# A change to a kernel

A Trainium2 kernel in raw Bass for eight cores. Each change is traced through the code before it is run; then its result is given, and at the end why.

## The inputs

From the reference program:

~~~python
kernel_name = 'mk_prb_d1_jaxref_4096_2be50a'
def setup_inputs(seed: int = 0):
    np.random.seed(seed)
    _w = jnp.asarray
    def _L0_attn_setup():
        import jax, jax.numpy as jnp
        import numpy as np
        IN_FEATURES = 4096
        OUT_FEATURES = 4096
        WEIGHT_SPARSITY = 0.9
        key = jax.random.key(seed)
        kx, kw, km, kb = jax.random.split(key, 4)
        x = jax.random.normal(kx, (4, 2048, IN_FEATURES), dtype=jnp.float32)
        dense_w = jax.random.normal(kw, (OUT_FEATURES, IN_FEATURES), dtype=jnp.float32)
        mask = jax.random.uniform(km, (OUT_FEATURES, IN_FEATURES)) >= WEIGHT_SPARSITY
        weight = dense_w * mask.astype(jnp.float32)
        bias = jax.random.uniform(kb, (OUT_FEATURES,), dtype=jnp.float32)
        return {'x': x, 'weight': weight, 'bias': bias}
    _L0_attn_in = _L0_attn_setup()
    def _L0_ffn_setup():
        import jax, jax.numpy as jnp
        import numpy as np
        B, S, D, I = (4, 2048, 4096, 11008)
        def _dequant_matmul(x, w_int8, scale):
            w = w_int8.astype(x.dtype)
            return jnp.einsum('bsd,od->bso', x, w) * scale
        key = jax.random.key(seed)
        ks = jax.random.split(key, 7)
        x = jax.random.normal(ks[0], (B, S, D), dtype=jnp.float32)
        gate_w = jax.random.randint(ks[1], (I, D), -127, 128, dtype=jnp.int32)
        up_w = jax.random.randint(ks[2], (I, D), -127, 128, dtype=jnp.int32)
        down_w = jax.random.randint(ks[3], (D, I), -127, 128, dtype=jnp.int32)
        gate_s = jax.random.uniform(ks[4], (1,), dtype=jnp.float32) * 0.01 + 0.001
        up_s = jax.random.uniform(ks[5], (1,), dtype=jnp.float32) * 0.01 + 0.001
        down_s = jax.random.uniform(ks[6], (1,), dtype=jnp.float32) * 0.01 + 0.001
        return {'x': x, 'gate_w': gate_w, 'gate_s': gate_s, 'up_w': up_w, 'up_s': up_s, 'down_w': down_w, 'down_s': down_s}
    _L0_ffn_in = _L0_ffn_setup()
    _d = {
        "L0_attn_x": _L0_attn_in["x"],
        "L0_attn_weight": _L0_attn_in["weight"],
        "L0_attn_bias": _L0_attn_in["bias"],
        "L0_ffn_gate_w": _L0_ffn_in["gate_w"],
        "L0_ffn_gate_s": _L0_ffn_in["gate_s"],
        "L0_ffn_up_w": _L0_ffn_in["up_w"],
        "L0_ffn_up_s": _L0_ffn_in["up_s"],
        "L0_ffn_down_w": _L0_ffn_in["down_w"],
        "L0_ffn_down_s": _L0_ffn_in["down_s"],
    }
    _x0 = _d["L0_attn_x"]
    _d["L0_attn_x"] = jax.random.normal(jax.random.fold_in(jax.random.key(seed), 1), (4, 2048, 4096), dtype=_x0.dtype)
    del _x0
    return _d
~~~

## The kernel

This version passes the check below.

~~~python
import numpy as np
import concourse.bass as bass
import concourse.mybir as mybir
from concourse.bass_utils import run_bass_kernel_spmd
from contextlib import ExitStack
F32 = mybir.dt.float32
F16 = mybir.dt.float16
BF16 = mybir.dt.bfloat16
I32 = mybir.dt.int32
AF = mybir.ActivationFunctionType
ALU = mybir.AluOpType
NCORES = 8
NTOK = 1024
HT = 512
D = 4096
DI = 11008
KT = 32
KH = 16
JT = 86
JH = 43
DTP = 16
EPS = 1e-5
HSCALE = 2.0 ** -27
SGMIN = 1e-30
KC = [15, 14, 14]
KC0 = [0, 15, 29]
NGU = 2 * JH
U_DN = NGU + DTP
NU = U_DN + len(KC) * DTP
ORDER = ("P1", "P5", "P6", "P2", "P7", "P3", "P4")
FIRST = [(0, "P1"), (0, "P2"), (0, "P5"), (1, "P1"), (1, "P2"), (1, "P5"), (0, "P3"), (0, "P6"),
         (0, "P7"), (1, "P3"), (1, "P6"), (0, "P4"), (1, "P7"), (1, "P4")]
MM_ORDER = FIRST + [(u, p) for u in range(2, NU) for p in ORDER]
MM = {x: n + 1 for n, x in enumerate(MM_ORDER)}
SM = {(u, p): 4 * u + n + 1 for u in range(NU) for n, p in enumerate(("S1", "S3", "S2", "S4"))}
CP_FIRST = [(0, "z1"), (0, "y1"), (1, "z1"), (1, "y1"), (0, "z2"), (1, "z2")]
CP = {x: n + 1 for n, x in enumerate(
    CP_FIRST + [(u, p) for u in range(2, NGU) for p in ("z1", "y1", "z2")])}
AD_FIRST = [(0, "11"), (1, "11"), (0, "22"), (0, "12"), (1, "22"), (1, "12")]
AD = {x: n + 1 for n, x in enumerate(
    AD_FIRST + [(u, p) for u in range(2, NGU) for p in ("11", "22", "12")])}
SI = {(j, p): 4 * j + n + 1 for j in range(JH) for n, p in enumerate(("11", "22", "12", "21"))}
HB = {(j, p): 4 * j + n + 1 for j in range(JH) for n, p in enumerate(("11", "22", "12", "21"))}
EV = {(u, p): 7 * (u - NGU) + n + 1 for u in range(NGU, NU) for n, p in enumerate(ORDER)}
def kcount(u):
    return KH if u < U_DN else KC[(u - U_DN) // DTP]
def build_program():
    nc = bass.Bass("TRN2", target_bir_lowering=False)
    xf = nc.dram_tensor("xf", [D, NTOK], F32, kind="ExternalInput").ap()
    wt = nc.dram_tensor("wt", [KT, 128, KT, 128], F32, kind="ExternalInput").ap()
    gp = nc.dram_tensor("gp", [JT, 128, KT, 128], I32, kind="ExternalInput").ap()
    up = nc.dram_tensor("up", [JT, 128, KT, 128], I32, kind="ExternalInput").ap()
    dw = nc.dram_tensor("dw", [DTP, 2, 128, 2, JH, 128], I32, kind="ExternalInput").ap()
    bs = nc.dram_tensor("bs", [128, KT], F32, kind="ExternalInput").ap()
    scl = nc.dram_tensor("scl", [128, 3], F32, kind="ExternalInput").ap()
    yt = nc.dram_tensor("yt", [D, NTOK], F32, kind="ExternalOutput").ap()
    yac = nc.dram_tensor("yac", [D, NTOK], F32, kind="Internal").ap()
    hfd = nc.dram_tensor("hfd", [7, 128, JH * HT], F16, kind="Internal").ap()
    es = ExitStack()
    sb = lambda name, shape, dt: es.enter_context(nc.sbuf_tensor(name, shape, dt))
    sem = lambda name: es.enter_context(nc.semaphore(name))
    xform = sb("xform", [128, 7 * KH * HT], F16)
    wraw = sb("wraw", [128, 2 * 2 * KT * 128], F16)
    wsum = sb("wsum", [128, 3 * KH * 128], F16)
    sil = sb("sil", [128, 4 * HT], F32)
    zs = sb("zs", [128, 3 * HT], F32)
    hf = sb("hf", [128, 2 * 7 * HT], F16)
    acc = sb("acc", [128, 2 * 4 * HT], F32)
    mr = sb("mr", [128, 4 * HT], F16)
    bias_sb = sb("bias_sb", [128, KT], F32)
    scl_sb = sb("scl_sb", [128, 16], F32)
    ones = sb("ones", [128, 128], F16)
    eps_sb = sb("eps_sb", [128, 1], F32)
    bank = [es.enter_context(nc.psum_tensor("ps%d" % i, [128, HT], F32)) for i in range(8)]
    sqb = hf[:, :].bitcast(BF16)
    s_cst = sem("s_cst")
    s_x = [sem("s_x%d" % i) for i in range(16)]
    s_top = [sem("s_top0"), sem("s_top1")]
    s_bot = [sem("s_bot0"), sem("s_bot1")]
    s_hst = [sem("s_hst0"), sem("s_hst1")]
    s_hld = [sem("s_hld%d" % i) for i in range(7)]
    s_ald = [sem("s_ald0"), sem("s_ald1")]
    s_ast = [sem("s_ast0"), sem("s_ast1")]
    s_one = sem("s_one")
    s_sq = sem("s_sq")
    s_stat = sem("s_stat")
    s_row = sem("s_row")
    s_ln = sem("s_ln")
    s_r = sem("s_r")
    s_xc = sem("s_xc")
    s_xf = sem("s_xf")
    s_scl = sem("s_scl")
    s_mm = sem("s_mm")
    s_sum = sem("s_sum")
    s_cp = sem("s_cp")
    s_silu = sem("s_silu")
    s_add = sem("s_add")
    s_h = sem("s_h")
    s_form = sem("s_form")
    s_ev = sem("s_ev")
    def quad(u, t, h, n):
        o = (((u % 2) * 2 + t) * 2 + h) * KH * 128
        return wraw[:, o:o + n * 128]
    def quad_k(u, t, h, k):
        o = (((u % 2) * 2 + t) * 2 + h) * KH * 128 + k * 128
        return wraw[:, o:o + 128]
    def wsm(i, n):
        return wsum[:, i * KH * 128:i * KH * 128 + n * 128]
    def wsm_k(i, k):
        return wsum[:, (i * KH + k) * 128:(i * KH + k + 1) * 128]
    def xg(f, k0, n):
        return xform[:, (f * KH + k0) * HT:(f * KH + k0 + n) * HT]
    def zb(u):
        return bank[(u % 2) * 3][:, :]
    def yb(u):
        return bank[(u % 2) * 3 + 1][:, :]
    def wb(u):
        return bank[(u % 2) * 3 + 2][:, :]
    def silt(i):
        return sil[:, i * HT:(i + 1) * HT]
    def zst(u, i):
        return (acc if u % 2 else zs)[:, i * HT:(i + 1) * HT]
    F1, F2, F3, F4, F5, F6, F7 = range(7)
    XQ = [(F1, 0), (F2, 1), (F4, 0), (F3, 1)]
    with es, nc.Block() as blk:
        @blk.sync
        def _(sy):
            sy.dma_start(bias_sb[:, :], bs).then_inc(s_cst, 16)
            sy.dma_start(scl_sb[:, 0:3], scl).then_inc(s_cst, 16)
            for j in range(JH):
                sy.wait_ge(s_form, 4 * (j + 1))
                sl = (j % 2) * 7 * HT
                sy.dma_start(
                    hfd[:, :, j * HT:(j + 1) * HT].rearrange("f p n -> p f n"),
                    hf[:, sl:sl + 7 * HT].rearrange("p (f n) -> p f n", f=7),
                ).then_inc(s_hst[j % 2], 16)
            sy.wait_ge(s_hst[0], 16 * ((JH + 1) // 2))
            sy.wait_ge(s_hst[1], 16 * (JH // 2))
            for c in range(len(KC)):
                ul = U_DN + c * DTP - 1
                k0, kc = KC0[c], KC[c]
                for f, p in ((F1, "P1"), (F5, "P5"), (F6, "P6"), (F2, "P2"), (F7, "P7"), (F3, "P3"), (F4, "P4")):
                    sy.wait_ge(s_mm, MM[ul, p])
                    sy.dma_start(xg(f, 0, kc), hfd[f, :, k0 * HT:(k0 + kc) * HT]).then_inc(s_hld[f], 16)
        @blk.gpsimd
        def _(g):
            def x_load(qi, gq):
                f, kh = XQ[qi]
                th = qi // 2
                r0 = (kh * KH + gq * 4) * 128
                g.dma_start(
                    xg(f, gq * 4, 4).rearrange("p (k n) -> p k n", k=4),
                    xf[r0:r0 + 512, th * HT:(th + 1) * HT].rearrange("(k p) n -> p k n", p=128),
                ).then_inc(s_x[qi * 4 + gq], 16)
            def w_load(u, t):
                o = ((u % 2) * 2 + t) * KT * 128
                dst = wraw[:, o:o + KT * 128]
                if u < NGU:
                    src = (gp, up)[u % 2][u // 2 + JH * t].rearrange("p k m -> p (k m)")
                elif u < U_DN:
                    src = wt[u - NGU + DTP * t].rearrange("p k m -> p (k m)")
                else:
                    c, d = divmod(u - U_DN, DTP)
                    src = dw[d, t][:, :, KC0[c]:KC0[c] + KC[c], :].rearrange("p h k m -> p h (k m)")
                    dst = dst.rearrange("p (h q) -> p h q", h=2)[:, :, 0:KC[c] * 128]
                g.dma_start(dst, src).then_inc((s_top, s_bot)[t][u % 2], 16)
            for gq in range(4):
                x_load(0, gq)
                x_load(1, gq)
            w_load(0, 0)
            for gq in range(4):
                x_load(2, gq)
                x_load(3, gq)
            w_load(0, 1)
            w_load(1, 0)
            w_load(1, 1)
            for u in range(2, NU):
                g.wait_ge(s_mm, MM[u - 2, "P2"])
                g.wait_ge(s_sum, SM[u - 2, "S4"])
                w_load(u, 0)
                g.wait_ge(s_mm, MM[u - 2, "P4"])
                w_load(u, 1)
        @blk.tensor
        def _(t):
            t.wait_ge(s_one, 1)
            for n in range(16):
                th, gq, kh = n // 8, n % 8 // 2, n % 2
                f = XQ[2 * th + kh][0]
                bx, bq = (bank[6], bank[7]) if th == 0 else (bank[3], bank[4])
                t.wait_ge(s_x[(2 * th + kh) * 4 + gq], 16)
                for k in range(4):
                    t.matmul(bx[:, :], ones[:, :], xg(f, gq * 4 + k, 1),
                             start=(n % 8 == 0 and k == 0), stop=(n % 8 == 7 and k == 3))
                t.wait_ge(s_sq, n + 1)
                for k in range(4):
                    o = ((n % 2) * 4 + k) * HT
                    i = t.matmul(bq[:, :], ones[:, :], sqb[:, o:o + HT],
                                 start=(n % 8 == 0 and k == 0), stop=(n % 8 == 7 and k == 3))
                i.then_inc(s_stat, 1)
            for u, p in MM_ORDER:
                n = kcount(u)
                c = (u - U_DN) // DTP
                newx = u >= U_DN and (u - U_DN) % DTP == 0
                def product(out, lhs, f, start, g0=0):
                    for k in range(n):
                        if u == 0 and g0 > 0 and k % 8 == 0:
                            t.wait_ge(s_xf, g0 + k // 8)
                        i = t.matmul(out, lhs(k), xg(f, k, 1), start=(start and k == 0),
                                     stop=(k == n - 1), skip_group_check=True)
                    i.then_inc(s_mm, 1)
                if p == "P1":
                    if 2 <= u < NGU + 2:
                        t.wait_ge(s_add, AD[u - 2, "12"])
                        if u % 2 == 0:
                            t.wait_ge(s_silu, SI[u // 2 - 1, "21"])
                        else:
                            t.wait_ge(s_h, HB[u // 2 - 1, "21"])
                    if u >= NGU + 2:
                        t.wait_ge(s_ev, EV[u - 2, "P4"])
                    t.wait_ge(s_top[u % 2], 16 * (u // 2 + 1))
                    if newx:
                        t.wait_ge(s_hld[F1], 16 * (c + 1))
                    product(zb(u), lambda k: quad_k(u, 0, 0, k), F1, True, 1)
                if p == "P2":
                    if newx:
                        t.wait_ge(s_hld[F2], 16 * (c + 1))
                    product(wb(u), lambda k: quad_k(u, 0, 1, k), F2, True, 3)
                if p == "P5":
                    t.wait_ge(s_sum, SM[u, "S1"])
                    if newx:
                        t.wait_ge(s_hld[F5], 16 * (c + 1))
                    product(yb(u), lambda k: wsm_k(0, k), F5, True, 7)
                if p == "P6":
                    t.wait_ge(s_sum, SM[u, "S2"])
                    if u < NGU:
                        t.wait_ge(s_cp, CP[u, "z1"])
                    else:
                        t.wait_ge(s_ev, EV[u, "P1"])
                    if newx:
                        t.wait_ge(s_hld[F6], 16 * (c + 1))
                    product(zb(u), lambda k: wsm_k(1, k), F6, False, 13)
                if p == "P7":
                    if u < NGU:
                        t.wait_ge(s_cp, CP[u, "z2"])
                    else:
                        t.wait_ge(s_ev, EV[u, "P6"])
                    if newx:
                        t.wait_ge(s_hld[F7], 16 * (c + 1))
                    product(zb(u), lambda k: quad_k(u, 1, 0, k), F7, False)
                if p == "P3":
                    t.wait_ge(s_sum, SM[u, "S4"])
                    if u < NGU:
                        t.wait_ge(s_cp, CP[u, "y1"])
                    else:
                        t.wait_ge(s_ev, EV[u, "P5"])
                    if newx:
                        t.wait_ge(s_hld[F3], 16 * (c + 1))
                    product(yb(u), lambda k: wsm_k(2, k), F3, False, 9)
                if p == "P4":
                    if u < NGU:
                        t.wait_ge(s_add, AD[u, "22"])
                    else:
                        t.wait_ge(s_ev, EV[u, "P7"])
                    if newx:
                        t.wait_ge(s_hld[F4], 16 * (c + 1))
                    product(zb(u), lambda k: quad_k(u, 1, 1, k), F4, False, 15)
        @blk.vector
        def _(v):
            def sum1(u):
                n = kcount(u)
                v.wait_ge(s_bot[u % 2], 16 * (u // 2 + 1))
                if u > 0:
                    v.wait_ge(s_mm, MM[u - 1, "P5"])
                v.tensor_add(wsm(0, n), quad(u, 1, 0, n), quad(u, 1, 1, n)).then_inc(s_sum, 1)
            def sum3(u):
                n = kcount(u)
                v.wait_ge(s_top[u % 2], 16 * (u // 2 + 1))
                v.tensor_sub(quad(u, 1, 0, n), quad(u, 0, 0, n), quad(u, 1, 0, n)).then_inc(s_sum, 1)
            def sum2(u):
                n = kcount(u)
                v.wait_ge(s_sum, SM[u, "S1"])
                if u > 0:
                    v.wait_ge(s_mm, MM[u - 1, "P6"])
                v.tensor_sub(wsm(1, n), wsm(0, n), quad(u, 0, 0, n)).then_inc(s_sum, 1)
            def sum4(u):
                n = kcount(u)
                v.wait_ge(s_sum, SM[u, "S2"])
                if u > 0:
                    v.wait_ge(s_mm, MM[u - 1, "P3"])
                v.tensor_sub(wsm(2, n), quad(u, 0, 1, n), wsm(1, n)).then_inc(s_sum, 1)
            v.memset(eps_sb[:, :], EPS)
            v.memset(ones[:, :], 1.0).then_inc(s_one, 1)
            v.wait_ge(s_cst, 32)
            v.tensor_scalar_mul(scl_sb[:, 3:4], scl_sb[:, 0:1], -1.0).then_inc(s_scl, 1)
            v.tensor_mul(scl_sb[:, 8:9], scl_sb[:, 1:2], scl_sb[:, 2:3])
            v.wait_ge(s_scl, 1)
            v.tensor_max(scl_sb[:, 4:5], scl_sb[:, 0:1], scl_sb[:, 3:4]).then_inc(s_scl, 1)
            v.wait_ge(s_scl, 2)
            v.tensor_scalar_max(scl_sb[:, 5:6], scl_sb[:, 4:5], SGMIN).then_inc(s_scl, 1)
            v.wait_ge(s_scl, 3)
            v.reciprocal(scl_sb[:, 6:7], scl_sb[:, 5:6]).then_inc(s_scl, 1)
            v.tensor_mul(scl_sb[:, 9:10], scl_sb[:, 8:9], scl_sb[:, 5:6]).then_inc(s_scl, 1)
            v.wait_ge(s_scl, 5)
            v.tensor_scalar_mul(scl_sb[:, 7:8], scl_sb[:, 6:7], HSCALE).then_inc(s_scl, 1)
            v.tensor_scalar_mul(scl_sb[:, 10:11], scl_sb[:, 9:10], 1.0 / HSCALE).then_inc(s_scl, 1)
            cu = scl_sb[:, 7:8]
            fd = scl_sb[:, 10:11]
            def square(n):
                th, gq, kh = n // 8, n % 8 // 2, n % 2
                f = XQ[2 * th + kh][0]
                o = (n % 2) * 4 * HT
                v.wait_ge(s_x[(2 * th + kh) * 4 + gq], 16)
                if n >= 2:
                    v.wait_ge(s_stat, n - 1)
                v.tensor_mul(sqb[:, o:o + 4 * HT], xg(f, gq * 4, 4), xg(f, gq * 4, 4)).then_inc(s_sq, 1)
            def rows(th):
                bx, bq = (bank[6], bank[7]) if th == 0 else (bank[3], bank[4])
                v.wait_ge(s_stat, 8 * (th + 1))
                v.tensor_scalar_mul(silt(0), bx[:, :], 1.0 / D).then_inc(s_row, 1)
                v.wait_ge(s_row, 4 * th + 1)
                v.tensor_copy(mr[:, 2 * th * HT:(2 * th + 1) * HT], silt(0)).then_inc(s_row, 1)
                v.tensor_mul(silt(1), silt(0), silt(0)).then_inc(s_row, 1)
                v.wait_ge(s_row, 4 * th + 3)
                v.scalar_tensor_tensor(silt(2), bq[:, :], 1.0 / D, silt(1),
                                       ALU.mult, ALU.subtract).then_inc(s_row, 1)
            def center(th, f, k0):
                x3 = xg(f, k0, 8).rearrange("p (k n) -> p k n", k=8)
                m = mr[:, 2 * th * HT:(2 * th + 1) * HT].unsqueeze(1).broadcast_to([128, 8, HT])
                v.tensor_sub(x3, x3, m).then_inc(s_xc, 1)
            def spread(th, f, k0, nc_):
                x3 = xg(f, k0, 8).rearrange("p (k n) -> p k n", k=8)
                r = mr[:, (2 * th + 1) * HT:(2 * th + 2) * HT].unsqueeze(1).broadcast_to([128, 8, HT])
                v.wait_ge(s_r, th + 1)
                v.wait_ge(s_xc, nc_)
                v.tensor_mul(x3, x3, r).then_inc(s_xf, 1)
            def hfs(j, f):
                o = ((j % 2) * 7 + f) * HT
                return hf[:, o:o + HT]
            def add11(u):
                v.wait_ge(s_mm, MM[u, "P2"])
                v.wait_ge(s_cp, CP[u, "z1"])
                v.tensor_add(zst(u, 0) if u % 2 else silt(0), wb(u), zst(u, 0)).then_inc(s_add, 1)
            def add22(u):
                v.wait_ge(s_mm, MM[u, "P7"])
                v.wait_ge(s_cp, CP[u, "y1"])
                v.tensor_add(zst(u, 1) if u % 2 else silt(3), zb(u), zst(u, 1)).then_inc(s_add, 1)
            def add12(u):
                v.wait_ge(s_mm, MM[u, "P3"])
                v.wait_ge(s_cp, CP[u, "z2"])
                v.tensor_add(zst(u, 2) if u % 2 else silt(1), yb(u), zst(u, 2)).then_inc(s_add, 1)
            def hmul(j, b, f, up_block, gate_block):
                v.wait_ge(s_silu, SI[j, b])
                v.scalar_tensor_tensor(hfs(j, f), up_block, cu, gate_block, ALU.mult, ALU.mult).then_inc(s_h, 1)
            def h11(u):
                if u >= 4:
                    v.wait_ge(s_hst[u // 2 % 2], 16 * (u // 4))
                v.wait_ge(s_add, AD[u, "11"])
                hmul(u // 2, "11", F1, zst(u, 0), silt(0))
            for n in range(8):
                square(n)
            rows(0)
            center(0, F1, 0)
            center(0, F1, 8)
            square(8)
            spread(0, F1, 0, 1)
            square(9)
            spread(0, F1, 8, 2)
            square(10)
            center(0, F2, 0)
            square(11)
            center(0, F2, 8)
            square(12)
            spread(0, F2, 0, 3)
            square(13)
            square(14)
            square(15)
            rows(1)
            spread(0, F2, 8, 4)
            center(1, F4, 0)
            center(1, F4, 8)
            spread(1, F4, 0, 5)
            spread(1, F4, 8, 6)
            for i in range(2):
                v.wait_ge(s_xf, 5 + i)
                v.tensor_sub(xg(F5, 8 * i, 8), xg(F4, 8 * i, 8), xg(F1, 8 * i, 8)).then_inc(s_xf, 1)
            sum1(0)
            center(1, F3, 0)
            center(1, F3, 8)
            spread(1, F3, 0, 7)
            spread(1, F3, 8, 8)
            sum3(0)
            sum2(0)
            add11(0)
            sum4(0)
            for i in range(2):
                v.wait_ge(s_xf, 9 + i)
                v.tensor_sub(xg(F7, 8 * i, 8), xg(F3, 8 * i, 8), xg(F4, 8 * i, 8)).then_inc(s_xf, 1)
            sum1(1)
            for i in range(2):
                v.wait_ge(s_xf, 11 + i)
                v.tensor_add(xg(F6, 8 * i, 8), xg(F7, 8 * i, 8), xg(F1, 8 * i, 8)).then_inc(s_xf, 1)
            add11(1)
            for i in range(2):
                v.wait_ge(s_xf, 13 + i)
                v.tensor_sub(xg(F4, 8 * i, 8), xg(F2, 8 * i, 8), xg(F6, 8 * i, 8)).then_inc(s_xf, 1)
            v.wait_ge(s_scl, 7)
            h11(1)
            sum3(1)
            sum2(1)
            sum4(1)
            add22(0)
            add12(0)
            for u in range(1, NGU):
                j, isup = divmod(u, 2)
                if u > 1:
                    add11(u)
                    if isup:
                        h11(u)
                sum1(u + 1)
                sum3(u + 1)
                add22(u)
                if isup:
                    v.wait_ge(s_add, AD[u, "22"])
                    hmul(j, "22", F3, zst(u, 1), silt(3))
                sum2(u + 1)
                add12(u)
                if isup:
                    v.wait_ge(s_add, AD[u, "12"])
                    hmul(j, "12", F4, zst(u, 2), silt(1))
                sum4(u + 1)
                if isup:
                    v.wait_ge(s_mm, MM[u, "P4"])
                    hmul(j, "21", F2, zb(u), silt(2))
                    v.wait_ge(s_h, HB[j, "12"])
                    v.tensor_sub(hfs(j, F5), hfs(j, F4), hfs(j, F1)).then_inc(s_form, 1)
                    v.tensor_sub(hfs(j, F7), hfs(j, F3), hfs(j, F4)).then_inc(s_form, 1)
                    v.wait_ge(s_form, 4 * j + 2)
                    v.tensor_add(hfs(j, F6), hfs(j, F7), hfs(j, F1)).then_inc(s_form, 1)
                    v.wait_ge(s_form, 4 * j + 3)
                    v.wait_ge(s_h, HB[j, "21"])
                    v.tensor_sub(hfs(j, F4), hfs(j, F2), hfs(j, F6)).then_inc(s_form, 1)
            for u in range(NGU, NU):
                q = u - NGU
                d = q % DTP
                at = u < U_DN
                ac = lambda i: acc[:, ((q % 2) * 4 + i) * HT:((q % 2) * 4 + i + 1) * HT]
                op = ALU.add if at else ALU.mult
                top = bias_sb[:, d:d + 1] if at else fd
                bot = bias_sb[:, DTP + d:DTP + d + 1] if at else fd
                def second(i, ps):
                    if at:
                        v.tensor_add(ac(i), ps, ac(i)).then_inc(s_ev, 1)
                    else:
                        v.scalar_tensor_tensor(ac(i), ps, fd, ac(i), ALU.mult, ALU.add).then_inc(s_ev, 1)
                v.wait_ge(s_mm, MM[u, "P1"])
                v.wait_ge(s_ald[q % 2], 16 * (q // 2 + 1))
                v.scalar_tensor_tensor(ac(0), zb(u), top, ac(0), op, ALU.add).then_inc(s_ev, 1)
                v.wait_ge(s_mm, MM[u, "P5"])
                v.scalar_tensor_tensor(ac(3), yb(u), bot, ac(3), op, ALU.add).then_inc(s_ev, 1)
                v.wait_ge(s_mm, MM[u, "P6"])
                v.scalar_tensor_tensor(ac(1), zb(u), top, ac(1), op, ALU.add).then_inc(s_ev, 1)
                v.wait_ge(s_mm, MM[u, "P2"])
                v.wait_ge(s_ev, EV[u, "P1"])
                second(0, wb(u))
                if u + 1 < NU:
                    sum1(u + 1)
                    sum3(u + 1)
                v.wait_ge(s_mm, MM[u, "P7"])
                v.wait_ge(s_ev, EV[u, "P5"])
                second(3, zb(u))
                if u + 1 < NU:
                    sum2(u + 1)
                v.wait_ge(s_mm, MM[u, "P3"])
                v.wait_ge(s_ev, EV[u, "P6"])
                second(1, yb(u))
                if u + 1 < NU:
                    sum4(u + 1)
                v.wait_ge(s_mm, MM[u, "P4"])
                v.scalar_tensor_tensor(ac(2), zb(u), bot, ac(2), op, ALU.add).then_inc(s_ev, 1)
        @blk.scalar
        def _(s):
            for th in range(2):
                s.wait_ge(s_row, 4 * (th + 1))
                s.activation(silt(3), silt(2), AF.Ln, bias=eps_sb[:, :]).then_inc(s_ln, 1)
                s.wait_ge(s_ln, th + 1)
                s.activation(mr[:, (2 * th + 1) * HT:(2 * th + 2) * HT], silt(3),
                             AF.Exp, scale=-0.5).then_inc(s_r, 1)
            sg = scl_sb[:, 0:1]
            def copy_z1(u):
                s.wait_ge(s_mm, MM[u, "P1"])
                s.copy(zst(u, 0), zb(u)).then_inc(s_cp, 1)
            def copy_y1(u):
                s.wait_ge(s_mm, MM[u, "P5"])
                s.copy(zst(u, 1), yb(u)).then_inc(s_cp, 1)
            def copy_z2(u):
                s.wait_ge(s_mm, MM[u, "P6"])
                s.copy(zst(u, 2), zb(u)).then_inc(s_cp, 1)
            def silu_of(u, b, i):
                s.wait_ge(s_add, AD[u, b])
                s.activation(silt(i), silt(i), AF.Silu, scale=sg).then_inc(s_silu, 1)
            def silu21(u):
                s.wait_ge(s_mm, MM[u, "P4"])
                if u >= 2:
                    s.wait_ge(s_h, HB[u // 2 - 1, "21"])
                s.activation(silt(2), zb(u), AF.Silu, scale=sg).then_inc(s_silu, 1)
            copy_z1(0)
            copy_y1(0)
            copy_z1(1)
            silu_of(0, "11", 0)
            copy_y1(1)
            copy_z2(0)
            silu_of(0, "22", 3)
            silu_of(0, "12", 1)
            copy_z2(1)
            silu21(0)
            for u in range(2, NGU):
                copy_z1(u)
                copy_y1(u)
                copy_z2(u)
                if u % 2 == 0:
                    silu_of(u, "11", 0)
                    silu_of(u, "22", 3)
                    silu_of(u, "12", 1)
                    silu21(u)
            def a_load(q):
                c, d = divmod(q, DTP)
                src = (xf if c == 0 else yac).rearrange("(t d p) n -> d p t n", t=2, p=128)[d]
                o = (q % 2) * 4 * HT
                s.dma_start(acc[:, o:o + 4 * HT].rearrange("p (t n) -> p t n", t=2),
                            src).then_inc(s_ald[q % 2], 16)
            s.wait_ge(s_h, HB[JH - 1, "12"])
            a_load(0)
            a_load(1)
            for q in range(NU - NGU):
                c, d = divmod(q, DTP)
                dst = (yt if c == len(KC) else yac).rearrange("(t d p) n -> d p t n", t=2, p=128)[d]
                o = (q % 2) * 4 * HT
                s.wait_ge(s_ev, 7 * (q + 1))
                s.dma_start(dst, acc[:, o:o + 4 * HT].rearrange("p (t n) -> p t n", t=2)
                            ).then_inc(s_ast[q % 2], 16)
                if q + 2 < NU - NGU:
                    s.wait_ge(s_ast[q % 2], 16 * (q // 2 + 1))
                    a_load(q + 2)
            s.wait_ge(s_ast[0], 16 * ((NU - NGU) // 2))
            s.wait_ge(s_ast[1], 16 * ((NU - NGU) // 2))
    return nc
_NC_CACHE = {}
def _get_program():
    if "nc" not in _NC_CACHE:
        _NC_CACHE["nc"] = build_program()
    return _NC_CACHE["nc"]
def kernel(L0_attn_x, L0_attn_weight, L0_attn_bias, L0_ffn_gate_w, L0_ffn_gate_s,
           L0_ffn_up_w, L0_ffn_up_s, L0_ffn_down_w, L0_ffn_down_s):
    x = np.ascontiguousarray(np.asarray(L0_attn_x, dtype=np.float32).reshape(NCORES * NTOK, D))
    W = np.asarray(L0_attn_weight, dtype=np.float32)
    b = np.asarray(L0_attn_bias, dtype=np.float32)
    G = np.asarray(L0_ffn_gate_w, dtype=np.int32)
    U = np.asarray(L0_ffn_up_w, dtype=np.int32)
    Dw = np.asarray(L0_ffn_down_w, dtype=np.int32)
    wth = np.ascontiguousarray(W.reshape(KT, 128, KT, 128).transpose(0, 3, 2, 1))
    gph = np.ascontiguousarray(G.reshape(JT, 128, KT, 128).transpose(0, 3, 2, 1))
    uph = np.ascontiguousarray(U.reshape(JT, 128, KT, 128).transpose(0, 3, 2, 1))
    dwh = np.ascontiguousarray(
        Dw.reshape(2, DTP, 128, 2, JH, 128).transpose(1, 0, 5, 3, 4, 2))
    bsh = np.ascontiguousarray(b.reshape(KT, 128).T)
    sclh = np.ascontiguousarray(np.broadcast_to(np.stack(
        [np.asarray(L0_ffn_gate_s, np.float32).reshape(()),
         np.asarray(L0_ffn_up_s, np.float32).reshape(()),
         np.asarray(L0_ffn_down_s, np.float32).reshape(())]).reshape(1, 3), (128, 3)))
    nc = _get_program()
    in_maps = []
    for c in range(NCORES):
        xf_c = np.ascontiguousarray(x[c * NTOK:(c + 1) * NTOK, :].T)
        in_maps.append({"xf": xf_c, "wt": wth, "gp": gph, "up": uph,
                        "dw": dwh, "bs": bsh, "scl": sclh})
    res = run_bass_kernel_spmd(nc, in_maps, core_ids=list(range(NCORES)))
    out = np.empty((NCORES * NTOK, D), dtype=np.float32)
    for c in range(NCORES):
        out[c * NTOK:(c + 1) * NTOK, :] = res.results[c]["yt"].T
    return out.reshape(4, 2048, D)
~~~

## The check

Each version is built for the chip and then run in the instruction-level simulator with its race detector on. The run must end, and the outputs must be finite and agree with the reference within bounds. A version can fail by a data race, a semaphore race, a deadlock, NaN or inf, wrong values, a read of memory that it has not written, or a refusal by the build. The simulator fills memory that was never written with NaN and refuses most reads of bytes that still belong to an earlier tile.

## Change 1, to the kernel above

~~~diff
--- before.py
+++ after.py
@@ -28,15 +28,15 @@
 U_DN = NGU + DTP
 NU = U_DN + len(KC) * DTP
 ORDER = ("P1", "P5", "P6", "P2", "P7", "P3", "P4")
-FIRST = [(0, "P1"), (0, "P2"), (0, "P5"), (1, "P1"), (1, "P2"), (1, "P5"), (0, "P3"), (0, "P6"),
-         (0, "P7"), (1, "P3"), (1, "P6"), (0, "P4"), (1, "P7"), (1, "P4")]
+FIRST = [(0, "P1"), (0, "P2"), (0, "P5"), (1, "P1"), (1, "P2"), (1, "P5"), (0, "P6"), (0, "P3"),
+         (0, "P7"), (1, "P6"), (1, "P3"), (1, "P7"), (0, "P4"), (1, "P4")]
 MM_ORDER = FIRST + [(u, p) for u in range(2, NU) for p in ORDER]
 MM = {x: n + 1 for n, x in enumerate(MM_ORDER)}
 SM = {(u, p): 4 * u + n + 1 for u in range(NU) for n, p in enumerate(("S1", "S3", "S2", "S4"))}
 CP_FIRST = [(0, "z1"), (0, "y1"), (1, "z1"), (1, "y1"), (0, "z2"), (1, "z2")]
 CP = {x: n + 1 for n, x in enumerate(
     CP_FIRST + [(u, p) for u in range(2, NGU) for p in ("z1", "y1", "z2")])}
-AD_FIRST = [(0, "11"), (1, "11"), (0, "22"), (0, "12"), (1, "22"), (1, "12")]
+AD_FIRST = [(0, "11"), (1, "11"), (0, "12"), (0, "22"), (1, "22"), (1, "12")]
 AD = {x: n + 1 for n, x in enumerate(
     AD_FIRST + [(u, p) for u in range(2, NGU) for p in ("11", "22", "12")])}
 SI = {(j, p): 4 * j + n + 1 for j in range(JH) for n, p in enumerate(("11", "22", "12", "21"))}
@@ -167,10 +167,10 @@
             for gq in range(4):
                 x_load(0, gq)
                 x_load(1, gq)
-            w_load(0, 0)
             for gq in range(4):
                 x_load(2, gq)
                 x_load(3, gq)
+            w_load(0, 0)
             w_load(0, 1)
             w_load(1, 0)
             w_load(1, 1)
@@ -238,7 +238,7 @@
                         t.wait_ge(s_ev, EV[u, "P1"])
                     if newx:
                         t.wait_ge(s_hld[F6], 16 * (c + 1))
-                    product(zb(u), lambda k: wsm_k(1, k), F6, False, 13)
+                    product(zb(u), lambda k: wsm_k(1, k), F6, False, 11)
                 if p == "P7":
                     if u < NGU:
                         t.wait_ge(s_cp, CP[u, "z2"])
@@ -246,7 +246,7 @@
                         t.wait_ge(s_ev, EV[u, "P6"])
                     if newx:
                         t.wait_ge(s_hld[F7], 16 * (c + 1))
-                    product(zb(u), lambda k: quad_k(u, 1, 0, k), F7, False)
+                    product(zb(u), lambda k: quad_k(u, 1, 0, k), F7, False, 13)
                 if p == "P3":
                     t.wait_ge(s_sum, SM[u, "S4"])
                     if u < NGU:
@@ -305,14 +305,6 @@
             v.tensor_scalar_mul(scl_sb[:, 10:11], scl_sb[:, 9:10], 1.0 / HSCALE).then_inc(s_scl, 1)
             cu = scl_sb[:, 7:8]
             fd = scl_sb[:, 10:11]
-            def square(n):
-                th, gq, kh = n // 8, n % 8 // 2, n % 2
-                f = XQ[2 * th + kh][0]
-                o = (n % 2) * 4 * HT
-                v.wait_ge(s_x[(2 * th + kh) * 4 + gq], 16)
-                if n >= 2:
-                    v.wait_ge(s_stat, n - 1)
-                v.tensor_mul(sqb[:, o:o + 4 * HT], xg(f, gq * 4, 4), xg(f, gq * 4, 4)).then_inc(s_sq, 1)
             def rows(th):
                 bx, bq = (bank[6], bank[7]) if th == 0 else (bank[3], bank[4])
                 v.wait_ge(s_stat, 8 * (th + 1))
@@ -356,26 +348,16 @@
                     v.wait_ge(s_hst[u // 2 % 2], 16 * (u // 4))
                 v.wait_ge(s_add, AD[u, "11"])
                 hmul(u // 2, "11", F1, zst(u, 0), silt(0))
-            for n in range(8):
-                square(n)
             rows(0)
             center(0, F1, 0)
             center(0, F1, 8)
-            square(8)
             spread(0, F1, 0, 1)
-            square(9)
             spread(0, F1, 8, 2)
-            square(10)
             center(0, F2, 0)
-            square(11)
             center(0, F2, 8)
-            square(12)
             spread(0, F2, 0, 3)
-            square(13)
-            square(14)
-            square(15)
+            spread(0, F2, 8, 4)
             rows(1)
-            spread(0, F2, 8, 4)
             center(1, F4, 0)
             center(1, F4, 8)
             spread(1, F4, 0, 5)
@@ -390,26 +372,25 @@
             spread(1, F3, 8, 8)
             sum3(0)
             sum2(0)
-            add11(0)
             sum4(0)
+            sum1(1)
             for i in range(2):
                 v.wait_ge(s_xf, 9 + i)
+                v.tensor_sub(xg(F6, 8 * i, 8), xg(F3, 8 * i, 8), xg(F5, 8 * i, 8)).then_inc(s_xf, 1)
+            add11(0)
+            for i in range(2):
                 v.tensor_sub(xg(F7, 8 * i, 8), xg(F3, 8 * i, 8), xg(F4, 8 * i, 8)).then_inc(s_xf, 1)
-            sum1(1)
-            for i in range(2):
-                v.wait_ge(s_xf, 11 + i)
-                v.tensor_add(xg(F6, 8 * i, 8), xg(F7, 8 * i, 8), xg(F1, 8 * i, 8)).then_inc(s_xf, 1)
             add11(1)
+            sum3(1)
+            sum2(1)
+            sum4(1)
+            add12(0)
             for i in range(2):
                 v.wait_ge(s_xf, 13 + i)
                 v.tensor_sub(xg(F4, 8 * i, 8), xg(F2, 8 * i, 8), xg(F6, 8 * i, 8)).then_inc(s_xf, 1)
+            add22(0)
             v.wait_ge(s_scl, 7)
             h11(1)
-            sum3(1)
-            sum2(1)
-            sum4(1)
-            add22(0)
-            add12(0)
             for u in range(1, NGU):
                 j, isup = divmod(u, 2)
                 if u > 1:
@@ -479,12 +460,26 @@
                 v.scalar_tensor_tensor(ac(2), zb(u), bot, ac(2), op, ALU.add).then_inc(s_ev, 1)
         @blk.scalar
         def _(s):
-            for th in range(2):
+            def square(n):
+                th, gq, kh = n // 8, n % 8 // 2, n % 2
+                f = XQ[2 * th + kh][0]
+                o = (n % 2) * 4 * HT
+                s.wait_ge(s_x[(2 * th + kh) * 4 + gq], 16)
+                if n >= 2:
+                    s.wait_ge(s_stat, n - 1)
+                s.activation(sqb[:, o:o + 4 * HT], xg(f, gq * 4, 4), AF.Square).then_inc(s_sq, 1)
+            def rstd(th):
                 s.wait_ge(s_row, 4 * (th + 1))
                 s.activation(silt(3), silt(2), AF.Ln, bias=eps_sb[:, :]).then_inc(s_ln, 1)
                 s.wait_ge(s_ln, th + 1)
                 s.activation(mr[:, (2 * th + 1) * HT:(2 * th + 2) * HT], silt(3),
                              AF.Exp, scale=-0.5).then_inc(s_r, 1)
+            for n in range(9):
+                square(n)
+            rstd(0)
+            for n in range(9, 16):
+                square(n)
+            rstd(1)
             sg = scl_sb[:, 0:1]
             def copy_z1(u):
                 s.wait_ge(s_mm, MM[u, "P1"])
@@ -509,9 +504,9 @@
             silu_of(0, "11", 0)
             copy_y1(1)
             copy_z2(0)
+            copy_z2(1)
             silu_of(0, "22", 3)
             silu_of(0, "12", 1)
-            copy_z2(1)
             silu21(0)
             for u in range(2, NGU):
                 copy_z1(u)
~~~

### Trace

**Step 1. The hunks in order.**
- Tables: `FIRST` becomes 0P1, 0P2, 0P5, 1P1, 1P2, 1P5, 0P6, 0P3, 0P7, 1P6, 1P3, 1P7, 0P4, 1P4. `AD_FIRST` puts (0,"12") before (0,"22"). These set the `s_mm` and `s_add` values.
- gpsimd: `w_load(0, 0)` moves behind all x loads.
- tensor: the P6 product's `s_xf` base goes from 13 to 11; P7 gains base 13.
- vector: `square` and its calls are removed; `spread(0, F2, 8, 4)` moves before `rows(1)`.
- vector startup: F6 is formed as F3 - F5 before F7; the sums, `add` calls and `h11(1)` are reordered.
- scalar: `square` arrives as an `AF.Square` activation into `sqb`; `rstd(0)` sits after square 8, `rstd(1)` after square 15.
- scalar: `copy_z2(1)` moves before the two `silu_of` calls.

**Step 2. `s_mm` and `s_add` numbers against issue order.** The tensor loop walks `MM_ORDER` itself, so the MM values follow: 0P1=1, 0P2=2, 0P5=3, 1P1=4, 1P2=5, 1P5=6, 0P6=7, 0P3=8, 0P7=9, 1P6=10, 1P3=11, 1P7=12, 0P4=13, 1P4=14. Vector issues add11(0), add11(1), add12(0), add22(0), then in trip u=1 add22(1), add12(1). That is exactly `AD_FIRST`, 1 to 6. Scalar copies run z1(0), y1(0), z1(1), y1(1), z2(0), z2(1), matching `CP_FIRST`. The silus run 11, 22, 12, 21, matching `SI`; "22" waits AD 4 and "12" waits AD 3.

**Step 3. `s_xf` numbers.** Increments in vector order: F1 1,2; F2 3,4; F4 5,6; F5 7,8; F3 9,10; F6 11,12; F7 13,14; final F4 15,16. Product bases are P1 1, P2 3, P5 7, P3 9, P6 11, P7 13, P4 15, each also waiting base+1 at k=8. Only u=0 waits, so does u=1 get ahead? In `FIRST` each product of u=1 follows the same product of u=0 on the tensor queue, so the wait has already been passed. `s_xc` runs 1 to 8 in the order of the `nc_` arguments.

**Step 4. The forming of F6, F7 and F4.** The new F6 is F3 - F5 with F5 = F4 - F1, which is F3 - F4 + F1, the value of the old F7 + F1. Only half-precision rounding differs, of the same size. F6's half i waits 9+i, covering F3 half i and both halves of F5. F7 has lost its wait, so is F3's second half complete? F6's i=1 trip on the same queue waited for 10, and F4's spreads were 5 and 6. The F4 overwrite waits 13+i, so F7 half i has finished reading F4 and F6 half i is written. The read-after-write hazard that the Trainium skill's VectorE page warns of is therefore covered by waits.

**Step 5. The squares on ScalarE.** The operands are [128, 2048] fp16 SBUF in, bf16 SBUF out. The skill's ScalarE page lists `Square`, and permits this free size. Slot reuse: square(2) waits `s_stat` 1, after the matmuls of n=0; square(15) waits 14, after n=13. Both are the previous users of those slots. Can vector's `center` overwrite x while scalar reads it? `rows(0)` waits `s_stat` 8, and each of those increments comes after the tensor engine waited `s_sq`, so squares 0 to 7 on F1 and F2 are finished. `rows(1)` waits 16, likewise for F4 and F3. `h11(1)` later writes `hf`, which `sqb` aliases; vector has already waited `s_stat` 16.

**Step 6. Startup cycle among scalar, vector and tensor.** Square 8 needs its x load and `s_stat` 7. `rstd(0)` waits `s_row` 4, produced by `rows(0)` after `s_stat` 8, which needs squares 0 to 7 only. Squares 9 to 15 follow. Vector waits `s_r` 1 in its spreads, then `s_stat` 16 in `rows(1)`; scalar needs nothing further from vector for those squares. `rows(1)` rewrites silt(0) to silt(2): vector has waited `s_r` 1, so Ln and Exp of th=0 are complete. Ln of th=1 rewrites silt(3) after `s_row` 8, which follows that same `s_r`.

**Step 7. Vector startup against tensor.** `sum1(1)` waits 0P5, which needs S1(0) and `s_xf` 8, both issued earlier. After F6, add11(0) waits 0P2 and CP 1. add11(1) waits 1P2 and CP 3; 1P1 needs its top weights only. `sum2(1)` waits 0P6: before it stand 1P5, needing `s_sum` 5 from `sum1(1)`, and F6 at 12. Both are earlier in vector. `sum4(1)` waits 0P3, with S4(0)=4 and F3=10 done. add12(0) waits CP 5, after silu 11 (AD 1) and copy_y1(1) (1P5). add22(0) waits 0P7, which needs CP 5 and F7=14. Nothing waits on a later vector instruction.

**Step 8. Trip u=1.** `sum1(2)` waits for the second bottom load, which waits 0P4=13. On the tensor queue 1P6 needs SM 7, 1P3 SM 8, 1P7 CP 6, and 0P4 AD 4 and `s_xf` 16. CP 6 comes from copy_z2(1) after 1P6=10, and it no longer sits behind the silus. So 0P4 runs before add22(1) is needed; 1P4 waits AD 5, given by add22(1) just afterwards. `hmul` 21 waits 1P4 and SI 4, the latter from 0P4.

**Step 9. PSUM and weight reuse with the new numbers.** P1(2) waits AD[0,"12"], now 3, below add22(0)'s 4. Does it overwrite bank 0 while add22(0) reads it? The tensor queue passed 0P4's `t.wait_ge(s_add, AD[u, "22"])` earlier, so the read is over; zs slot 1 is safe through the same wait. P4(0) also starts after that read, P7(0) after copy_z2(0). P7's differenced weights need S3(0)=2, and 0P6, now earlier, waited 3; 1P6 waited 7 against S3(1)=6. Statistics banks 3 and 4 are rewritten by 1P1, after 0P5 waited `s_xf` 7, itself past `rows(1)`. Bottom weights of u=0 are replaced after 13, past 0P7=9.

**Step 10. The moved load.** `w_load(0, 0)` is still the first `s_top[0]` increment and its region is unused before it. From u=2 the tables keep offsets 14, 6 and 6 with the unchanged order.

**Step 11. Forecast.** No fault was found. The riskiest new access is P1(2) into bank 0 behind the lowered AD value, closed by the wait at 0P4. Next is the wait-free F7 pair, closed by the wait for 10 before F6's second half. The version should pass.

Verdict before the run: it passes the check (chance of passing: 91 in 100).

### Result

The version passed the check. It also gave the right result on a Trainium2 chip.

## Why change 1 passed

A near version failed with a data race:

~~~text
RaceCondition: Single-core race (core 0)
READ(wsum) without proper synchronization with prior op WRITE(wsum) which is DVE instruction #38, but this READ is only synchronized with DVE instructions through #35.
Prior Instruction I-18883 : DVE TensorTensor out=[dt.float16@wsum_set:[[6144, 128], [1, 2048]]] in=[dt.float16@wraw_set+12288:[[16384, 128], [1, 2048]], dt.float16@wraw_set+14336:[[16384, 128], [1, 2048]]] op=AluOpType.add  update:S[s_sum]++1
Current Instruction I-18887 : DVE TensorTensor out=[dt.float16@wsum_set+2048:[[6144, 128], [1, 2048]]] in=[dt.float16@wsum_set:[[6144, 128], [1, 2048]], dt.float16@wraw_set:[[16384, 128], [1, 2048]]] op=AluOpType.subtract  update:S[s_sum]++1
~~~

From that version to this one:

~~~diff
--- before.py
+++ after.py
@@ -371,11 +371,11 @@
             spread(1, F3, 0, 7)
             spread(1, F3, 8, 8)
-            sum1(1)
             sum3(0)
             sum2(0)
+            sum4(0)
+            sum1(1)
             for i in range(2):
                 v.wait_ge(s_xf, 9 + i)
                 v.tensor_sub(xg(F6, 8 * i, 8), xg(F3, 8 * i, 8), xg(F5, 8 * i, 8)).then_inc(s_xf, 1)
-            sum4(0)
             add11(0)
             for i in range(2):
~~~

The fragile place is slot 0 of `wsum`. `wsm(0)` holds unit 0's bottom sum until `sum2(0)` has read it, and `sum1(1)` then overwrites the same slot. In this version vector issues `sum1(0)`, `sum3(0)`, `sum2(0)`, `sum4(0)`, `sum1(1)`, so `s_sum` reaches 1 to 5 exactly as `SM` numbers them. `sum4(0)` runs `v.wait_ge(s_sum, SM[u, "S2"])`, a wait for 3, so `sum2(0)` has finished reading before `sum1(1)` writes. The wait for `MM[0, "P5"]` covers the tensor engine's read.

The near version put `sum1(1)` ahead of `sum3(0)`. In its message the write takes `wraw` at 12288 and 14336, the two bottom quads of unit 1, so it is `sum1(1)`. The reader takes `wraw` at 0 and writes `wsum` at 2048, so it is `sum2(0)`. Its `v.wait_ge(s_sum, SM[u, "S1"])` asks only for 1, which `sum1(0)` gave, and the last DVE write it is ordered behind is #35, not #38. That `sum2(0)` would also have used unit 1's sum in place of unit 0's follows from the code; not run.

The deciding rule is from the code and the message: the wait for 1 still names `sum1(0)`, but it orders nothing issued after that writer's count, so a later write to the same slot stays unordered with the read.

The trace in hindsight. The forecast was right, but no step tested the place where the near version broke. Step 7 treats "`sum1(1)` waits 0P5" only as a possible cycle, and step 2 checks the `s_mm`, `s_add`, `CP` and `SI` orders without the `SM` order; neither asks whether `sum2(0)` is finished with `wsm(0)`. Steps 3, 4, 8 and 9 close the moved waits soundly.

One false detail, step 9: "banks 3 and 4 are rewritten by 1P1". 1P1 writes bank 3 (`zb(1)`); bank 4 is `yb(1)`, written by 1P5. Both follow 0P5 on the tensor queue, so its conclusion stands.

The result settles that the regrouped F6 of step 4 stays within the bounds. No step rested on left-out lines.

To carry over. When a producer for the next unit is moved among the current unit's steps, check that every reader of the shared slot has finished before it, and that each semaphore count still falls to the instruction its table names.
